# A change to a kernel

A Trainium2 kernel in raw Bass. Each change is traced through the code before it is run; then its result is given, and at the end why.

## The inputs

The reference program's inputs, by name, type and shape:

~~~text
x: float32 [64, 64, 128]
ctx_1024: float32 [64, 64, 128]
mask_BxSx1_ff1: float32 [64, 64, 1]
mask_BxSx1024_bf0: bool [64, 64, 128]
mask_Bx1xSxS2_if1: int32 [64, 1, 64, 64]
mask_Bx1xSxS2_ik0: int32 [64, 1, 64, 64]
L0_xattn_content_bias: float32 [16, 64]
L0_xattn_position_bias: float32 [16, 64]
L0_xattn_Wq: float32 [128, 1024]
L0_xattn_Wk: float32 [128, 1024]
L0_xattn_Wv: float32 [128, 1024]
L0_xattn_Wr: float32 [128, 1024]
L0_xattn_Wo: float32 [1024, 128]
L0_xattn_ln1_g: float32 [128]
L0_xattn_ln1_b: float32 [128]
L0_xattn_W1: float32 [128, 512]
L0_xattn_b1: float32 [512]
L0_xattn_W2: float32 [512, 128]
L0_xattn_b2: float32 [128]
L0_xattn_ln2_g: float32 [128]
L0_xattn_ln2_b: float32 [128]
L1_xattn_msa_Wv: float32 [8, 8]
L1_xattn_msa_Wk: float32 [8, 8]
L1_xattn_msa_Wq: float32 [8, 8]
L1_xattn_msa_Wo: float32 [128, 128]
L1_xattn_msa_bo: float32 [128]
L1_xattn_ca_Wv: float32 [8, 8]
L1_xattn_ca_Wk: float32 [8, 8]
L1_xattn_ca_Wq: float32 [8, 8]
L1_xattn_ca_Wo: float32 [128, 128]
L1_xattn_ca_bo: float32 [128]
L1_xattn_ff_W1: float32 [512, 128]
L1_xattn_ff_b1: float32 [512]
L1_xattn_ff_W2: float32 [128, 512]
L1_xattn_ff_b2: float32 [128]
L1_xattn_ln1_g: float32 [128]
L1_xattn_ln1_b: float32 [128]
L1_xattn_ln2_g: float32 [128]
L1_xattn_ln2_b: float32 [128]
L1_xattn_ln3_g: float32 [128]
L1_xattn_ln3_b: float32 [128]
L2_xattn_Wt: float32 [128, 128]
L2_xattn_bt: float32 [128]
L2_xattn_Wv: float32 [128, 128]
L2_xattn_bv: float32 [128]
L2_xattn_Wg: float32 [128, 256]
L2_xattn_bg: float32 [128]
L2_xattn_gamma: float32 [128]
L2_xattn_beta: float32 [128]
L3_xattn_sa_ln_g: float32 [128]
L3_xattn_sa_ln_b: float32 [128]
L3_xattn_sa_in_w: float32 [384, 128]
L3_xattn_sa_in_b: float32 [384]
L3_xattn_sa_out_w: float32 [128, 128]
L3_xattn_sa_out_b: float32 [128]
L3_xattn_ca_q_ln_g: float32 [128]
L3_xattn_ca_q_ln_b: float32 [128]
L3_xattn_ca_kv_ln_g: float32 [128]
L3_xattn_ca_kv_ln_b: float32 [128]
L3_xattn_ca_in_w: float32 [384, 128]
L3_xattn_ca_in_b: float32 [384]
L3_xattn_ca_out_w: float32 [128, 128]
L3_xattn_ca_out_b: float32 [128]
L3_xattn_moe_ln_g: float32 [128]
L3_xattn_moe_ln_b: float32 [128]
L3_xattn_router_w: float32 [8, 128]
L3_xattn_router_b: float32 [8]
L3_xattn_e_fc1_w: float32 [8, 512, 128]
L3_xattn_e_fc1_b: float32 [8, 512]
L3_xattn_e_fc2_w: float32 [8, 128, 512]
L3_xattn_e_fc2_b: float32 [8, 128]
~~~

## The kernel

This version passes the check below. Parts that the changes do not touch are left out, as marked.

~~~python
from contextlib import ExitStack
import numpy as np
import concourse.bass as bass
from concourse import mybir
F32 = mybir.dt.float32
F32R = mybir.dt.float32r
BF16 = mybir.dt.bfloat16
U8 = mybir.dt.uint8
I32 = mybir.dt.int32
U32 = mybir.dt.uint32
ALU = mybir.AluOpType
ACT = mybir.ActivationFunctionType
AX = mybir.AxisListType
P = 128
S = 64
D = 128
H = 16
KL = 128
DK = 64
HD = D // H
FF = 512
FC = FF // P
NE = 8
QT = 4
EPS = 1e-5
MASKED = -1e20
LOWEST = -3e38
WORK = 13472
COLS = {}
# ... lines 30 to 35 left out
NCOLS = sum(n for _, n in COLS.values())
ROW = D + 2
ROWS = ("ln01_g", "ln01_b", "l0_b2", "ln02_g", "ln02_b", "msa_bo", "ln11_g", "ln11_b", "ca1_bo", "ln12_g",
        "ln12_b", "l1_b2", "ln13_g", "ln13_b", "l2_g", "l2_b", "sa_bo", "ca_bo", "misc", "plan")
def wait(e, sem, value):
    if not (isinstance(value, int) and value <= 0):
        e.wait_ge(sem, value)
def wait_alone(e, sem, value):
    wait(e, sem, value)
    e.nop(nofuse=True)
def opening(k):
    return isinstance(k, int) and k == -1
def walk(e, units, step):
    step(-1, 0, True, False, False)
    step(-1, 1, True, True, False)
    with e.Fori(0, units // 2 - 1) as k:
        step(k, 0, True, True, True)
        step(k, 1, True, True, True)
    step(units // 2 - 1, 0, False, True, True)
    step(units // 2 - 1, 1, False, False, True)
def walk_late(e, units, step):
    step(-1, 0, True, False, False, False)
    step(-1, 1, True, True, False, False)
    step(0, 0, True, True, True, False)
    step(0, 1, True, True, True, True)
    if units > 4:
        with e.Fori(1, units // 2 - 1) as k:
            step(k, 0, True, True, True, True)
            step(k, 1, True, True, True, True)
    step(units // 2 - 1, 0, False, True, True, True)
    step(units // 2 - 1, 1, False, False, True, True)
    step(units // 2, 0, False, False, False, True)
def build(nc, a, out):
    NB = a["x"].shape[0]
    NT = NB * S // P
    NQ = NT // QT
    NTOK = NB * S
    GROUP = QT * P
    NG = NE - 1 + 2 * NTOK // GROUP
    ctx = ExitStack()
    with ctx:
        def sb(name, shape, dt=F32):
            return ctx.enter_context(nc.sbuf_tensor("sb_" + name, shape, dt))
        sems = {}
        def sem(name):
            if name not in sems:
                sems[name] = ctx.enter_context(nc.semaphore("is_" + name))
            return sems[name]
        PS = ctx.enter_context(nc.psum_tensor("PS", [P, 8, 512], F32))
        X = sb("X", [P, NT, D])
# ... lines 86 to 120 left out
        with ExitStack() as first:
            QR_parts, tables, rel_bias, probs_area, probsT = (
                first.enter_context(nc.sbuf_tensor("sb_" + name, shape, dt))
# ... lines 124 to 131 left out
        def col(name):
            at, n = COLS[name]
            return cols[:, at:at + n]
        def row(name):
            if name in BASES:
                return bases[:, BASES.index(name), :]
            return rows[:, ROWS.index(name), :]
        BASES = ("ca1_base", "sa_base", "ca_base")
# ... lines 140 to 163 left out
        def meet(e, phase):
            e.drain().then_inc(sem("phase_done"), 1)
            e.wait_ge(sem("phase_done"), 5 * (phase + 1))
        def moments_vector(e, kind, count, source, stats, moments, tiles):
            wait_alone(e, sem(kind + "_moments_kept"), count - 1)
            for t in range(tiles):
                ins = e.bn_stats(stats[:, t], source(t))
            ins.then_inc(sem(kind + "_stats"), 1)
            wait_alone(e, sem(kind + "_stats"), count)
            for t in range(tiles):
                ins = e.bn_aggr(moments[:, t], stats[:, t])
            ins.then_inc(sem(kind + "_moments"), 1)
        def inv_std_pool(e, kind, count, moments, var_eps, mean, inv_std, t0, tiles):
            wait_alone(e, sem(kind + "_moments"), count)
            e.tensor_scalar(var_eps[:, 0:tiles], moments[:, 0:tiles, 1], EPS, None, ALU.add)\
                .then_inc(sem(kind + "_var_eps"), 1)
            e.tensor_tensor(mean[:, bass.ds(t0, tiles)], moments[:, 0:tiles, 0], zeros[:, 0:tiles], ALU.add)
            wait_alone(e, sem(kind + "_var_eps"), count)
            e.tensor_tensor(inv_std[:, bass.ds(t0, tiles)], var_eps[:, 0:tiles], half_power[:, 0:tiles], ALU.pow)\
                .then_inc(sem(kind + "_moments_kept"), 1)
# ... lines 184 to 188 left out
        def x_moments_vector(e, phase, count, t0, tiles):
            moments_vector(e, "x", x_before[phase] + count, lambda t: X[:, bass.ds(t0 + t, 1)].rearrange("p a d -> p (a d)"),
                           next_stats, next_moments, tiles)
        def x_inv_std_pool(e, phase, count, t0, tiles):
            inv_std_pool(e, "x", x_before[phase] + count, next_moments, next_var_eps, tile_mean, tile_inv_std, t0, tiles)
        QK, VO = (tables[:, i] for i in range(2))
# ... lines 195 to 221 left out
        mask8 = ctx.enter_context(nc.sbuf_tensor("mask8", [S, 2, 2, KL], U8))
        mask_bias = ctx.enter_context(nc.sbuf_tensor("mask_bias", [S, 2, 2, KL], BF16))
        expert_halves = nc.dram_tensor("expert_halves", [2 * NE, P, 2 * FF], F32, kind="Internal").ap()
        expert_rows = nc.dram_tensor("expert_rows", [(NE + 1) * NTOK, ROW], F32, kind="Internal").ap()
        expert_outs = nc.dram_tensor("expert_outs", [2 * NTOK + GROUP, D], F32, kind="Internal").ap()
        scratch = nc.dram_tensor("rel_scratch", [2, H, S * (KL + 1)], F32, kind="Internal").ap()
        SCALE0 = float(DK) ** -0.5
        ctx_in, x_in = a["ctx"], a["x"]
        def use_head(m):
            return m if isinstance(m, int) and m < 2 else 9 * m
        def use_rel(m, g):
            return 2 + g if isinstance(m, int) and m == 0 else 9 * m + 1 + g
        def use_qk(m, g):
            return use_rel(m, g) + 4
        def kept_head(m):
            return m if isinstance(m, int) and m < 2 else 5 * m
        def kept_rel(m, g):
            return 2 + g if isinstance(m, int) and m == 0 else 5 * m + 1 + g
        def l0_sync(e, c):
            def load_tokens(u, m):
                e.dma_start(kv_in[0:S, u], ctx_in[bass.ds(2 * m, 2)].rearrange("b s d -> s b d"))\
                    .then_inc(sem(f"l0_kv_loaded{u}"), 16)
                e.dma_start(kv_in[S:P, u], x_in[bass.ds(2 * m, 2)].rearrange("b s d -> s b d"))\
                    .then_inc(sem(f"l0_kv_loaded{u}"), 16)
                e.dma_start(mask8[:, u], a["mask0"][bass.ds(2 * m, 2)].rearrange("b s k -> s b k"))\
                    .then_inc(sem(f"l0_mask_loaded{u}"), 16)
# ... lines 248 to 256 left out
            def shift_relative(m):
                wait_alone(e, sem("l0_rel_kept"), kept_rel(m, 3) + 1)
                wait_alone(e, sem("l0_rel_read"), 32 * m)
                for b in range(2):
                    e.dma_start(scratch[b].rearrange("h (q c) -> q h c", q=S), rel_sb[S * b:S * b + S])\
                        .then_inc(sem("l0_rel_written"), 16)
                wait_alone(e, sem("l0_rel_written"), 32 * m + 32)
                wait_alone(e, sem("l0_rows_done"), 4 * m)
                for hh in range(2):
                    src = scratch[:, :, S:S + S * KL].rearrange("b (n two) (q k) -> two q (b n) k", two=2, q=S)
                    e.dma_start(rel_shifted[S * hh:S * hh + S].rearrange("p b n k -> p (b n) k"), src[hh])\
                        .then_inc(sem("l0_rel_read"), 16)
            def step(k, u, head, front, back):
                n = 2 * k + u
                m = n + 2
                if head and not opening(k):
                    wait_alone(e, sem("l0_kv_kept"), m - 1)
                    wait_alone(e, sem("l0_projected"), use_qk(m - 1, 0))
                    wait_alone(e, sem("l0_mask_ready"), m - 1)
                    load_tokens(u, m)
                if front:
                    shift_relative(n + 1)
# ... lines 279 to 294 left out
            def fetch_expert(k):
                e.dma_start(e_raw[:, :], a["e_W"][bass.ds(k, 1)].rearrange("a p c -> p (a c)"))\
                    .then_inc(sem("expert_loaded"), 16)
            def split_expert(k):
                wait_alone(e, sem("expert_loaded"), 16 * k + 16)
                e.tensor_tensor(e_halves[:, 0], e_raw[:, :], zeros[:, 0:1].to_broadcast([P, FF]), ALU.add)\
                    .then_inc(sem("expert_split"), 1)
                wait_alone(e, sem("expert_split"), 2 * k + 1)
                e.tensor_tensor(e_halves[:, 1], e_raw[:, :], e_halves[:, 0].bitcast(F32), ALU.subtract)\
                    .then_inc(sem("expert_split"), 1)
            def store_expert(k):
                wait_alone(e, sem("expert_split"), 2 * k + 2)
                e.dma_start(expert_halves[bass.ds(k, 1)].rearrange("a p c -> p (a c)"),
                            e_halves[:, :, :].bitcast(F32).rearrange("p a c -> p (a c)"))\
                    .then_inc(sem("expert_stored"), 16)
# ... lines 310 to 333 left out
            def bank():
                n = used[0]
                used[0] += 1
                wait(e, sem("l0_table_drained"), n - 1)
                return PS[:, n % 2]
# ... lines 339 to 379 left out
                def drained(j):
                    if j == 0:
                        wait(e, sem("l0_pkvT_kept"), 4 * n)
                    elif j == 1:
                        wait(e, sem("l0_out_added"), n)
                    elif j < 6:
                        e.wait_ge(sem("l0_probsT_kept"), 4 * n + j - 1)
                    else:
                        e.wait_ge(sem("l0_pkvT_kept"), 4 * n + j - 5)
                    return PS[:, 2 + (u + j) % 2]
                def transpose_probs(b):
                    e.wait_ge(sem("l0_probs_ready"), 2 * n + b + 1)
                    for g in range(2):
                        o = drained(2 * b + g)
                        for i in range(4):
                            ins = e.transpose(o[:, i * P:i * P + P], probs[:, u, b, 4 * g + i], ident[:, :])
                        ins.then_inc(sem("l0_context_done"), 1)
# ... lines 397 to 440 left out
            def transpose_kv(k, u, m):
                e.wait_ge(sem(f"l0_kv_loaded{u}"), 32 * (k + 2))
                if not opening(k):
                    e.wait_ge(sem("l0_qk_kept"), 4 * (m - 1) + 3)
                for b in range(2):
                    ins = e.transpose(PS[:, u, b * P:b * P + P], kv_in[:, u, b], ident[:, :])
                ins.then_inc(sem("l0_projected"), 1)
# ... lines 448 to 479 left out
            def keep_kvT(m, u):
                e.wait_ge(sem("l0_projected"), use_head(m) + 1)
                wait(e, sem("l0_scores_done"), 4 * (m - 1))
                transposed = PS[:, u, 0:2 * KL].rearrange("p (b a k) -> p a b k", b=2, a=2)
                e.tensor_copy(kvT[:, u], transposed)
                e.tensor_copy(own_hi[:, u].rearrange("p (b k) -> p b k", b=2), transposed[:, 1])\
                    .then_inc(sem("l0_rel_kept"), 1)
                e.wait_ge(sem("l0_rel_kept"), kept_head(m) + 1)
                e.tensor_tensor(own_lo[:, u].rearrange("p (b k) -> p b k", b=2), kvT[:, u, 1],
                                own_hi[:, u].bitcast(F32).rearrange("p (b k) -> p b k", b=2), ALU.subtract)\
                    .then_inc(sem("l0_own_split"), 1)
# ... lines 491 to 496 left out
                def normalise(b):
                    e.wait_ge(sem("l0_exp_done"), 2 * n + b + 1)
                    e.reciprocal(row_inv[:, u, b], row_sum[:, u, b]).then_inc(sem("l0_inv_ready"), 1)
                    e.wait_ge(sem("l0_inv_ready"), 2 * n + b + 1)
                    e.tensor_tensor(probs[:, u, b], probs[:, u, b],
                                    row_inv[:, u, b].unsqueeze(2).to_broadcast([P, 8, KL]), ALU.mult)\
                        .then_inc(sem("l0_probs_ready"), 1)
# ... lines 504 to 597 left out
        mask_int = ctx.enter_context(nc.sbuf_tensor("mask_int", [P, 2, S], I32))
        att_mask = ctx.enter_context(nc.sbuf_tensor("att_mask", [P, 2, S], BF16))
        SCALE1, SCALE3 = float(D) ** -0.5, float(HD) ** -0.5
        ATT = [
# ... lines 602 to 610 left out
        def tile(t):
            return X[:, bass.ds(t, 1)].rearrange("p a d -> p (a d)")
        BLANKS = NE * NTOK // NT
        def blank_rows(e, at):
            e.dma_start(expert_rows[bass.ds(at, BLANKS)].rearrange("(r p n) c -> p r (n c)", n=QT, p=P),
                        blank[:, :, :].rearrange("p n c -> p (n c)").unsqueeze(1)
                        .to_broadcast([P, BLANKS // GROUP, QT * ROW]))\
                .then_inc(sem("rows_blank"), 16)
# ... lines 619 to 681 left out
            def transpose_probs(n, u, j):
                e.wait_ge(sem("att_exp_done"), 2 * n + j + 1)
                wait(e, sem("att_probsT_kept"), 2 * n + j - 1)
                for i in range(4):
                    ins = e.transpose(PS[:, 4 + j, i * P:i * P + P], att_probs[:, u, 8 * j + 2 * i:8 * j + 2 * i + 2],
                                      ident[:, :])
                ins.then_inc(sem("att_probsT_done"), 1)
# ... lines 689 to 828 left out
                def exponent(j):
                    m, v = n + 1, 1 - u
                    e.wait_ge(sem("att_shifted"), 2 * m + j + 1)
                    e.activation(att_probs[:, v, 8 * j:8 * j + 8], att_probs[:, v, 8 * j:8 * j + 8], ACT.Exp,
                                 scale=c["scale"]).then_inc(sem("att_exp_done"), 1)
# ... lines 834 to 886 left out
        def tiles(m):
            return X[:, bass.ds(QT * m, QT)]
# ... lines 889 to 917 left out
        def quad_transpose_tensor(e, base, k, u):
            m = base + 2 * k + u + 2
            e.wait_ge(sem("quad_normed"), m + 1)
            wait(e, sem("quad_T_kept"), m)
            for t in range(QT):
                ins = e.transpose(PS[:, 0, P * t:P * t + P], q_tok[:, u, t], ident[:, :])
            ins.then_inc(sem("quad_transposed"), 1)
# ... lines 925 to 937 left out
        def quad_split_pool(e, base, split_base, k, u):
            m = 2 * k + u + 2
            e.wait_ge(sem("quad_T_kept"), base + m + 1)
            e.tensor_tensor(qT_lo[:, u], qT[:, u], qT_hi[:, u].bitcast(F32), ALU.subtract)\
                .then_inc(sem("quad_T_split"), 1)
        def product_in_parts(e, o, left, right):
            for i, (l, r) in enumerate(((0, 0), (0, 1), (1, 0))):
                ins = e.matmul(o, left[l], right[r], start=(i == 0), stop=(i == 2))
            return ins
        ff_h = carve((2, FC, QT * P), quad_end)
        FFN = [dict(i=0, q=0, w1=w_l0ff1, w2=w_l0ff2, b1="l0_b1", b2="l0_b2", norm=("ln01_g", "ln01_b"), masked=True),
# ... lines 949 to 954 left out
            def step(k, u, head, front, back):
                if head:
                    m = 2 * k + u + 2
                    e.wait_ge(sem("quad_normed"), c["q"] * NQ + m + 1)
                    e.tensor_tensor(tiles(m), q_tok[:, u], row(c["b2"]).unsqueeze(1).to_broadcast([P, QT, D]), ALU.add)\
                        .then_inc(sem("ff_base_ready"), 1)
                    quad_split_pool(e, c["q"] * NQ, c["i"] * NQ, k, u)
                if back:
                    n = 2 * k + u
                    x_inv_std_pool(e, f"ff{c['i']}", n + 1, QT * n, QT)
# ... lines 965 to 990 left out
            def step(k, u, head, front, back):
                n = c["i"] * NQ + 2 * k + u
                if head:
                    quad_norm_vector(e, base, k, u, c["norm"], c["masked"], sem("ff_base_ready"))
                if back:
                    e.wait_ge(sem("ff_out_done"), n + 1)
                    e.wait_ge(sem("ff_base_ready"), n + 1)
                    xs = tiles(n - c["i"] * NQ)
                    e.tensor_tensor(xs, xs, PS[:, 5 + u].rearrange("p (t d) -> p t d", t=QT), ALU.add)\
                        .then_inc(sem("ff_added"), 1)
                    wait_alone(e, sem("ff_added"), n + 1)
                    x_moments_vector(e, f"ff{c['i']}", n - c["i"] * NQ + 1, QT * (n - c["i"] * NQ), QT)
# ... lines 1003 to 1005 left out
            def step(k, u, head, front, back):
                n = c["i"] * NQ + 2 * k + u
                if head:
                    wait(e, sem("ff_h_done"), FC * (n + 1))
                    quad_keep_scalar(e, c["q"] * NQ, k, u)
                if front:
                    m, v = n + 1, 1 - u
                    wait(e, sem("ff_out_done"), m - 1)
                    for f in range(FC):
                        e.wait_ge(sem("ff_h_done"), FC * m + f + 1)
                        e.activation(ff_h[:, v, f], PS[:, 1 + f], ACT.Relu, bias=col(c["b1"])[:, f:f + 1])\
                            .then_inc(sem("ff_h_ready"), 1)
            walk(e, NQ, step)
        NBU = QT * P // S
# ... lines 1020 to 1040 left out
        LQ = 2
# ... lines 1042 to 1235 left out
        MAX_ROW = (NE + 1) * NTOK - GROUP
        ROUTING = ("logits", "top", "gap", "top_at", "at_f", "den", "hits", "gate0", "both", "gate1", "both_sum",
                   "carry", "place", "picked", "slots_f", "slots")
        def routed(name, quads):
            if isinstance(quads, int) and quads <= 0:
                return 0
            return len(ROUTING) * (quads - 1) + ROUTING.index(name) + 1
# ... lines 1243 to 1245 left out
            e.wait_ge(sem("rows_blank"), 16 * (NT + NTOK // BLANKS))
            def step(k, u, head, front, back):
                n = 2 * k + u
                m, v = n + 1, 1 - u
                if head:
                    if not opening(k):
                        wait_alone(e, sem(f"rows_scattered{u}"), 128 * (k + 1))
                    e.tensor_copy(rows_out[:, u, :, :, D].bitcast(U32),
                                  ids[:, 0:2 * NT].rearrange("p (i t) -> p i t", i=2)[:, :, bass.ds(QT * (n + 2), QT)])\
                        .then_inc(sem("rows_numbered"), 1)
                if front:
                    e.wait_ge(sem("routing"), routed("gap", m + 1))
                    wait(e, sem("routing"), routed("gate1", m))
                    e.tensor_tensor(gap_exp, euler, gap, ALU.pow).then_inc(sem("moe_gap_exp"), 1)
                    wait_alone(e, sem("rows_numbered"), m + 1)
                    wait_alone(e, sem("rows_doubled"), m + 1)
                    wait_alone(e, sem("routing"), routed("gate1", m + 1))
                    wait_alone(e, sem("routing"), routed("slots", m + 1))
                    for i in range(2):
                        for t in range(QT):
                            e.indirect_dma_start(
                                out=expert_rows, out_offset=bass.IndirectOffsetOnAxis(ap=slots[:, v, i, t:t + 1], axis=0),
                                in_=rows_out[:, v, i, t], in_offset=None).then_inc(sem(f"rows_scattered{v}"), 16)
            walk(e, NQ, step)
            for u in range(2):
                e.wait_ge(sem(f"rows_scattered{u}"), 128 * NQ // 2)
        def route_tensor(e, c):
            def step(k, u, head, front, back):
                n = 2 * k + u
                m, v = n + 1, 1 - u
                if front:
                    e.wait_ge(sem("moe_hT_kept"), m + 1)
                    wait(e, sem("routing"), routed("logits", m))
                    for t in range(QT):
                        ins = e.matmul(PS[:, 1, NE * t:NE * t + NE], h_T[:, v, P * t:P * t + P], w_router[:, :],
                                       start=True, stop=True)
                    ins.then_inc(sem("moe_logits_done"), 1)
                if head:
                    e.wait_ge(sem("moe_normed"), n + 3)
                    wait(e, sem("moe_hT_kept"), n + 2)
                    for t in range(QT):
                        ins = e.transpose(PS[:, 0, P * t:P * t + P], rows_out[:, u, 0, t, 0:D], ident[:, :])
                    ins.then_inc(sem("moe_transposed"), 1)
                if front:
                    e.wait_ge(sem("routing"), routed("both", m + 1))
                    wait(e, sem("routing"), routed("carry", m))
                    wait(e, sem("routing"), routed("place", m))
                    o = PS[:, 2, 0:QT * NE]
                    e.matmul(o, before_tok[:, :], both[:, v].rearrange("p t x -> p (t x)"), start=True, stop=False,
                             skip_group_check=True)
                    for t in range(QT - 1):
                        e.matmul(o[:, NE * (t + 1):].rearrange("p (t x) -> p t x", x=NE), all_ones,
                                 both[:, v, t].unsqueeze(1).to_broadcast([P, QT - 1 - t, NE]), start=False, stop=False,
                                 skip_group_check=True)
                    e.matmul(o.rearrange("p (t x) -> p t x", x=NE), all_ones,
                             carry[:, v].unsqueeze(1).to_broadcast([P, QT, NE]), start=False, stop=True,
                             skip_group_check=True).then_inc(sem("moe_prefix_done"), 1)
            e.wait_ge(sem("moe_ones"), 1)
            walk(e, NQ, step)
            e.wait_ge(sem("routing"), routed("carry", NQ))
            e.matmul(PS[:, 3, 0:NE], all_ones, carry[:, NQ % 2], start=True, stop=True).then_inc(sem("moe_counted"), 1)
        def route_vector(e, c):
            misc = row("misc")
            each = lambda x: x.unsqueeze(2).to_broadcast([P, QT, NE])
            e.memset(all_ones, 1.0)
            e.memset(carry[:, 0], 0.0).then_inc(sem("moe_ones"), 1)
            e.wait_ge(sem("moe_ones"), 1)
            def step(k, u, head, front, back):
                n = 2 * k + u
                m, v = n + 1, 1 - u
                if head:
                    if not opening(k):
                        wait_alone(e, sem(f"rows_scattered{u}"), 128 * (k + 1))
                        wait_alone(e, sem("moe_transposed"), n + 1)
                    for t in range(QT):
                        at = bass.ds(QT * (n + 2) + t, 1)
                        ins = e.tensor_scalar(rows_out[:, u, 0, t, 0:D], X[:, at].rearrange("p a d -> p (a d)"),
                                              tile_mean[:, at], tile_inv_std[:, at], ALU.subtract, ALU.mult)
                    ins.then_inc(sem("moe_normed"), 1)
                if front:
                    e.wait_ge(sem("moe_logits_done"), m + 1)
                    e.tensor_tensor(logits, PS[:, 1, 0:QT * NE].rearrange("p (t x) -> p t x", t=QT),
                                    misc[:, 0:NE].unsqueeze(1).to_broadcast([P, QT, NE]), ALU.add)\
                        .then_inc(sem("routing"), 1)
                    wait_alone(e, sem("routing"), routed("logits", m + 1))
                    for t in range(QT):
                        ins = e.max(top[:, t], logits[:, t])
                    ins.then_inc(sem("routing"), 1)
                    e.wait_ge(sem("routing"), routed("top", m + 1))
                    e.tensor_tensor(gap, top[:, :, 1], top[:, :, 0], ALU.subtract).then_inc(sem("routing"), 1)
                    for t in range(QT):
                        ins = e.max_index(top_at[:, t], top[:, t], logits[:, t])
                    ins.then_inc(sem("routing"), 1)
                    e.wait_ge(sem("routing"), routed("top_at", m + 1))
                    e.tensor_copy(top_at_f, top_at[:, :, 0:2].rearrange("p t i -> p i t")).then_inc(sem("routing"), 1)
                    e.wait_ge(sem("moe_gap_exp"), m + 1)
                    e.tensor_scalar(gap_den, gap_exp, 1.0, None, ALU.add).then_inc(sem("routing"), 1)
                    e.wait_ge(sem("routing"), routed("at_f", m + 1))
                    for i in range(2):
                        ins = e.tensor_tensor(hit[:, i], misc[:, NE:2 * NE].unsqueeze(1).to_broadcast([P, QT, NE]),
                                              each(top_at_f[:, i]), ALU.is_equal)
                    ins.then_inc(sem("routing"), 1)
                    e.wait_ge(sem("routing"), routed("den", m + 1))
                    e.reciprocal(rows_out[:, v, 0, :, D + 1], gap_den).then_inc(sem("routing"), 1)
                    e.wait_ge(sem("routing"), routed("hits", m + 1))
                    wait(e, sem("moe_prefix_done"), m - 1)
                    e.tensor_tensor(both[:, v], hit[:, 0], hit[:, 1], ALU.add).then_inc(sem("routing"), 1)
                    e.wait_ge(sem("routing"), routed("gate0", m + 1))
                    e.tensor_tensor(rows_out[:, v, 1, :, D + 1], gap_exp, rows_out[:, v, 0, :, D + 1], ALU.mult)\
                        .then_inc(sem("routing"), 1)
                    e.wait_ge(sem("routing"), routed("both", m + 1))
                    e.tensor_reduce(both_sum, both[:, v].rearrange("p t x -> p x t"), AX.X, ALU.add)\
                        .then_inc(sem("routing"), 1)
                    e.wait_ge(sem("routing"), routed("both_sum", m + 1))
                    wait(e, sem("moe_prefix_done"), m)
                    e.tensor_tensor(carry[:, 1 - v], carry[:, v], both_sum, ALU.add).then_inc(sem("routing"), 1)
                    e.wait_ge(sem("moe_prefix_done"), m + 1)
                    e.tensor_tensor(place, PS[:, 2, 0:QT * NE].rearrange("p (t x) -> p t x", t=QT),
                                    misc[:, 2 * NE:3 * NE].unsqueeze(1).to_broadcast([P, QT, NE]), ALU.add)\
                        .then_inc(sem("routing"), 1)
                    e.wait_ge(sem("routing"), routed("place", m + 1))
                    for i in range(2):
                        ins = e.tensor_tensor(picked[:, i], hit[:, i], place, ALU.mult)
                    ins.then_inc(sem("routing"), 1)
                    e.wait_ge(sem("routing"), routed("picked", m + 1))
                    e.tensor_reduce(slots_f, picked, AX.X, ALU.add).then_inc(sem("routing"), 1)
                    e.wait_ge(sem("routing"), routed("slots_f", m + 1))
                    e.tensor_copy(slots[:, v], slots_f).then_inc(sem("routing"), 1)
            walk(e, NQ, step)
            made = [0]
            def planned(ins):
                made[0] += 1
                ins.then_inc(sem("moe_plan"), 1)
                e.wait_ge(sem("moe_plan"), made[0])
            table = row("plan")
            sizes, numbers = table[:, 0:NE], table[:, NE:NE + NG]
            e.wait_ge(sem("moe_counted"), 1)
            planned(e.tensor_copy(n_rows, PS[:, 3, 0:NE]))
            planned(e.tensor_tensor(filled, n_rows.unsqueeze(2).to_broadcast([P, NE, NE]),
                                    sizes.unsqueeze(1).to_broadcast([P, NE, NE]), ALU.is_gt))
            planned(e.tensor_reduce(n_groups, filled, AX.X, ALU.add))
            planned(e.tensor_tensor(upto, n_groups.unsqueeze(1).to_broadcast([P, NE, NE]),
                                    table[:, D // 2:D // 2 + NE * NE].rearrange("p (a b) -> p a b", a=NE), ALU.mult))
            planned(e.tensor_reduce(groups_upto, upto, AX.X, ALU.add))
            planned(e.tensor_tensor(past, groups_upto.unsqueeze(1).to_broadcast([P, NG, NE]),
                                    numbers.unsqueeze(2).to_broadcast([P, NG, NE]), ALU.is_le))
            planned(e.tensor_tensor(past_groups, past, n_groups.unsqueeze(1).to_broadcast([P, NG, NE]), ALU.mult))
            planned(e.tensor_reduce(at_expert, past, AX.X, ALU.add))
            planned(e.tensor_reduce(first_group, past_groups, AX.X, ALU.add))
            planned(e.tensor_tensor(at_group, numbers, first_group, ALU.subtract))
            planned(e.tensor_scalar(group_row, at_expert, float(NTOK // GROUP), None, ALU.mult))
            planned(e.tensor_tensor(at_group, at_group, group_row, ALU.add))
            planned(e.tensor_scalar(plan[:, 0], at_group, float(GROUP), None, ALU.mult))
            planned(e.tensor_scalar(plan[:, 1], at_expert, float(NE - 1), None, ALU.min))
        def route_scalar(e, c):
            def step(k, u, head, front, back):
                m = 2 * k + u + 2
                if head:
                    e.wait_ge(sem("moe_transposed"), m + 1)
                    wait(e, sem("moe_logits_done"), m - 1)
                    e.activation(h_T[:, u], PS[:, 0], ACT.Identity, bias=col("moe_b"), scale=col("moe_g"))\
                        .then_inc(sem("moe_hT_kept"), 1)
                    if not opening(k):
                        wait_alone(e, sem(f"rows_scattered{u}"), 128 * (k + 1))
                    e.activation(rows_out[:, u, 1, :, 0:D], rows_out[:, u, 0, :, 0:D], ACT.Copy)\
                        .then_inc(sem("rows_doubled"), 1)
            walk(e, NQ, step)
        RB, BB = 6, 4
        rows_in = carve((RB, QT, ROW), quad_end)
        g_T = carve((2, QT * P))
        h_full = carve((FC, QT * P))
        y_T = carve((2, QT * P))
        y_rows = carve((2, QT, D))
        e_bias = carve((BB, FC + 1))
        x_hi, x_lo = qT_parts
        h_hi, h_lo = h_parts
        def returned(i, j):
            return h_parts[i][:, j // 2, 2 * (j % 2):2 * (j % 2) + 2].bitcast(F32)\
                .rearrange("p a (t d) -> p (a t) d", d=D)
        def moe_sync(e, c):
            def load_rows(s):
                wait_alone(e, sem("moe_returned"), 16 * QT * (s - RB + 1))
                r = e.value_load(plan[0:1, 0, s:s + 1], min_val=0, max_val=MAX_ROW)
                e.dma_start(rows_in[:, s % RB], expert_rows[bass.ds(r, GROUP)].rearrange("(p t) c -> p t c", p=P))\
                    .then_inc(sem(f"moe_rows_loaded{s % 4}"), 16)
            def load_weights(s, i):
                if i == 0:
                    wait_alone(e, sem("moe_h_done"), FC * (s - 1))
                    wait_alone(e, sem("moe_y_kept"), s - BB + 1)
                else:
                    wait_alone(e, sem("moe_down_done"), s - 1)
                x = e.value_load(plan[0:1, 1, s:s + 1], min_val=0, max_val=NE - 1)
                e.dma_start((w_up, w_down)[i][:, s % 2].bitcast(F32).rearrange("p a c -> p (a c)"),
                            expert_halves[bass.ds(2 * x + i, 1)].rearrange("a p c -> p (a c)"))\
                    .then_inc(sem(f"moe_{('up', 'down')[i]}_loaded{s % 2}"), 16)
                if i == 0:
                    e.dma_start(e_bias[:, s % BB], a["e_bias"][bass.ds(x, 1)].rearrange("a p c -> p (a c)"))\
                        .then_inc(sem(f"moe_up_loaded{s % 2}"), 16)
            load_rows(0)
            load_weights(0, 0)
            for s in range(NG):
                if s + 1 < NG:
                    load_rows(s + 1)
                    load_weights(s + 1, 0)
                load_weights(s, 1)
            e.wait_ge(sem("moe_returned"), 16 * QT * NG)
            e.wait_ge(sem("moe_down_done"), NG)
            for j in range(4):
                for i in range(2):
                    e.dma_start(returned(i, j), expert_outs[bass.ds(i * NTOK + j * NTOK // 4, NTOK // 4)]
                                .rearrange("(t p) d -> p t d", p=P)).then_inc(sem(f"moe_rows_loaded{j}"), 16)
            for j in range(4):
                e.wait_ge(sem("moe_mixed"), 2 * j + 2)
                e.dma_start(out.rearrange("(t b) s d -> (b s) t d", b=2)[:, NT // 4 * j:NT // 4 * (j + 1)],
                            X[:, NT // 4 * j:NT // 4 * (j + 1)]).then_inc(sem("out_written"), 16)
        def moe_tensor(e, c):
            for s in range(-1, NG + 2):
                u = s % 2
                if s + 1 < NG:
                    g = s + 1
                    e.wait_ge(sem(f"moe_rows_loaded{g % 4}"), 16 * (g // 4 + 1))
                    wait(e, sem("moe_x_kept"), g)
                    for t in range(QT):
                        ins = e.transpose(PS[:, 0, P * t:P * t + P], rows_in[:, g % RB, t, 0:D], ident[:, :])
                    ins.then_inc(sem("moe_x_transposed"), 1)
                if 0 <= s < NG:
                    e.wait_ge(sem(f"moe_up_loaded{u}"), 32 * (s // 2 + 1))
                    e.wait_ge(sem("moe_x_split"), s + 1)
                    for f in range(FC):
                        wait(e, sem("moe_h_ready"), FC * (s - 1) + f + 1)
                        product_in_parts(e, PS[:, 1 + f], [w_up[:, u, i, P * f:P * f + P] for i in range(2)],
                                         (x_hi[:, u], x_lo[:, u])).then_inc(sem("moe_h_done"), 1)
                if 0 <= s - 2 < NG:
                    g = s - 2
                    e.wait_ge(sem("moe_y_kept"), g + 1)
                    wait(e, sem("moe_y_ready"), g)
                    for t in range(QT):
                        ins = e.transpose(PS[:, 7, P * t:P * t + P], y_T[:, u, P * t:P * t + P], ident[:, :])
                    ins.then_inc(sem("moe_y_transposed"), 1)
                if 0 <= s - 1 < NG:
                    g, v = s - 1, 1 - u
                    e.wait_ge(sem(f"moe_down_loaded{v}"), 16 * (g // 2 + 1))
                    wait(e, sem("moe_y_kept"), g - 1)
                    for f in range(FC):
                        e.wait_ge(sem("moe_h_split"), FC * g + f + 1)
                        for j, (l, r) in enumerate(((0, 0), (0, 1), (1, 0))):
                            ins = e.matmul(PS[:, 5 + v], w_down[:, v, l, P * f:P * f + P], h_parts[r][:, v, f],
                                           start=(f == j == 0), stop=(f == FC - 1 and j == 2))
                    ins.then_inc(sem("moe_down_done"), 1)
        def moe_scalar(e, c):
            for s in range(-1, NG + 2):
                u = s % 2
                if s + 1 < NG:
                    g, v = s + 1, 1 - u
                    e.wait_ge(sem("moe_x_transposed"), g + 1)
                    wait(e, sem("moe_x_split"), g - 1)
                    e.activation(g_T[:, v], PS[:, 0], ACT.Identity, bias=col("moe_b"), scale=col("moe_g"))
                    wait(e, sem("moe_h_done"), FC * (g - 1))
                    e.activation(x_hi[:, v], PS[:, 0], ACT.Identity, bias=col("moe_b"), scale=col("moe_g"))\
                        .then_inc(sem("moe_x_kept"), 1)
                if 0 <= s < NG:
                    e.wait_ge(sem(f"moe_up_loaded{u}"), 32 * (s // 2 + 1))
                    for f in range(FC):
                        e.wait_ge(sem("moe_h_done"), FC * s + f + 1)
                        wait(e, sem("moe_h_split"), FC * (s - 1) + f + 1)
                        e.activation(h_full[:, f], PS[:, 1 + f], ACT.Gelu, bias=e_bias[:, s % BB, f:f + 1])\
                            .then_inc(sem("moe_h_ready"), 1)
                if 0 <= s - 2 < NG:
                    g = s - 2
                    e.wait_ge(sem("moe_y_transposed"), g + 1)
                    wait_alone(e, sem("moe_returned"), 16 * QT * (g - 1))
                    for t in range(QT):
                        ins = e.activation(y_rows[:, u, t], PS[:, 7, P * t:P * t + P], ACT.Copy,
                                           scale=rows_in[:, g % RB, t, D + 1:ROW])
                    ins.then_inc(sem("moe_y_ready"), 1)
                if 0 <= s - 1 < NG:
                    g, v = s - 1, 1 - u
                    e.wait_ge(sem("moe_down_done"), g + 1)
                    wait(e, sem("moe_y_transposed"), g - 1)
                    e.activation(y_T[:, v], PS[:, 5 + v], ACT.Identity, bias=e_bias[:, g % BB, FC:FC + 1])\
                        .then_inc(sem("moe_y_kept"), 1)
        def moe_vector(e, c):
            for s in range(-1, NG):
                u = s % 2
                if s + 1 < NG:
                    g, v = s + 1, (s + 1) % 2
                    e.wait_ge(sem("moe_x_kept"), g + 1)
                    wait(e, sem("moe_h_done"), FC * (g - 1))
                    e.tensor_tensor(x_lo[:, v], g_T[:, v], x_hi[:, v].bitcast(F32), ALU.subtract)\
                        .then_inc(sem("moe_x_split"), 1)
                if 0 <= s < NG:
                    wait(e, sem("moe_down_done"), s - 1)
                    for f in range(FC):
                        e.wait_ge(sem("moe_h_ready"), FC * s + f + 1)
                        e.tensor_copy(h_hi[:, u, f], h_full[:, f]).then_inc(sem("moe_h_rounded"), 1)
                        e.wait_ge(sem("moe_h_rounded"), FC * s + f + 1)
                        e.tensor_tensor(h_lo[:, u, f], h_full[:, f], h_hi[:, u, f].bitcast(F32), ALU.subtract)\
                            .then_inc(sem("moe_h_split"), 1)
            for j in range(4):
                e.wait_ge(sem(f"moe_rows_loaded{j}"), 16 * ((NG - j + 3) // 4) + 32)
                xs = X[:, NT // 4 * j:NT // 4 * (j + 1)]
                for i in range(2):
                    wait(e, sem("moe_mixed"), 2 * j + i)
                    e.tensor_tensor(xs, xs, returned(i, j), ALU.add).then_inc(sem("moe_mixed"), 1)
        def moe_pool(e, c):
            for g in range(NG):
                e.wait_ge(sem("moe_y_ready"), g + 1)
                wait_alone(e, sem("moe_returned"), 16 * QT * g)
                for t in range(QT):
                    e.indirect_dma_start(
                        out=expert_outs, out_offset=bass.IndirectOffsetOnAxis(
                            ap=rows_in[:, g % RB, t, D:D + 1].bitcast(U32), axis=0),
                        in_=y_rows[:, g % 2, t], in_offset=None).then_inc(sem("moe_returned"), 16)
        L0 = dict(sync=l0_sync, gpsimd=l0_pool, tensor=l0_tensor, vector=l0_vector, scalar=l0_scalar)
        AT = dict(sync=att_sync, gpsimd=att_pool, tensor=att_tensor, vector=att_vector, scalar=att_scalar)
        FN = dict(gpsimd=ff_pool, tensor=ff_tensor, vector=ff_vector, scalar=ff_scalar)
        L2 = dict(gpsimd=l2_pool, tensor=l2_tensor, vector=l2_vector, scalar=l2_scalar)
        ROUTE = dict(gpsimd=route_pool, tensor=route_tensor, vector=route_vector, scalar=route_scalar)
        MOE = dict(sync=moe_sync, gpsimd=moe_pool, tensor=moe_tensor, vector=moe_vector, scalar=moe_scalar)
        PHASES = [(L0, None), (FN, FFN[0]), (AT, ATT[0]), (AT, ATT[1]), (FN, FFN[1]), (L2, None), (AT, ATT[2]),
                  (AT, ATT[3]), (ROUTE, None), (MOE, None)]
        block = ctx.enter_context(nc.Block())
        @block.sync
        def _(e):
            for n, (kind, c) in enumerate(PHASES):
                if "sync" in kind:
                    kind["sync"](e, c)
                meet(e, n + 1)
            e.wait_ge(sem("out_written"), 64)
        @block.gpsimd
        def _(e):
            for n, (kind, c) in enumerate(PHASES):
                if "gpsimd" in kind:
                    kind["gpsimd"](e, c)
                meet(e, n + 1)
        @block.tensor
        def _(e):
            for n, (kind, c) in enumerate(PHASES):
                kind["tensor"](e, c)
                meet(e, n + 1)
        @block.vector
        def _(e):
            for n, (kind, c) in enumerate(PHASES):
                kind["vector"](e, c)
                meet(e, n + 1)
        @block.scalar
        def _(e):
            for n, (kind, c) in enumerate(PHASES):
                kind["scalar"](e, c)
                meet(e, n + 1)
def lay_out(i):
    c = np.ascontiguousarray
    f = {k: np.asarray(v) for k, v in i.items()}
    T = {}
    NB = f["x"].shape[0]
    T["x"] = f["x"]
    T["ctx"] = f["ctx_1024"]
    T["token_mask"] = c(f["mask_BxSx1_ff1"].reshape(NB * S // P, P).T)
    T["mask0"] = f["mask_BxSx1024_bf0"]
    T["mask1"] = f["mask_Bx1xSxS2_ik0"].reshape(NB, S, S)
    T["mask2"] = f["mask_Bx1xSxS2_if1"].reshape(NB, S, S)
    L0, L1, L2, L3 = ({k[len(p):]: v for k, v in f.items() if k.startswith(p)}
                      for p in ("L0_xattn_", "L1_xattn_", "L2_xattn_", "L3_xattn_"))
    for n in ("Wq", "Wk", "Wv"):
        T[f"l0_{n}T"] = c(L0[n].reshape(D, H, DK).transpose(2, 1, 0))
    T["l0_Wr"] = L0["Wr"].reshape(D, H, DK)
    T["l0_Wo"] = c(L0["Wo"].reshape(H, DK, D).transpose(1, 0, 2))
    T["l0_cb"] = c(L0["content_bias"].T)
    T["l0_pb"] = c(L0["position_bias"].T)
    T["l0_W1"] = L0["W1"]
    T["l0_W2"] = c(L0["W2"].reshape(FC, P, D).transpose(1, 0, 2))
    T["l1_W1"] = c(L1["ff_W1"].T)
    T["l1_W2"] = c(L1["ff_W2"].T.reshape(FC, P, D).transpose(1, 0, 2))
    def blocks(w):
        o = np.zeros((D, D), np.float32)
        for h in range(H):
            o[HD * h:HD * h + HD, HD * h:HD * h + HD] = w.T
        return o
    for n, p in (("msa", "msa"), ("ca1", "ca")):
        T["w_" + n] = c(np.stack([blocks(L1[f"{p}_W{x}"]) for x in "qkv"], axis=1))
        T["wo_" + n] = c(L1[f"{p}_Wo"].T)
    for n in ("sa", "ca"):
        T["w_" + n] = c(L3[n + "_in_w"].reshape(3, D, D).transpose(2, 0, 1))
        T["wo_" + n] = c(L3[n + "_out_w"].T)
    T["l2_W"] = c(np.stack([L2["Wt"].T, L2["Wv"].T, L2["Wg"][:, :D].T, L2["Wg"][:, D:].T], axis=1))
    T["router"] = c(L3["router_w"].T)
    up = L3["e_fc1_w"].transpose(0, 2, 1)
    down = L3["e_fc2_w"].reshape(NE, D, FC, P).transpose(0, 3, 2, 1).reshape(NE, P, FF)
    T["e_W"] = c(np.stack([up, down], axis=1).reshape(2 * NE, P, FF))
    T["e_bias"] = c(np.concatenate([L3["e_fc1_b"].reshape(NE, FC, P).transpose(0, 2, 1),
                                    L3["e_fc2_b"][:, :, None]], axis=2))
    T["before_tok"] = np.triu(np.ones((P, P), np.float32), 1)
    T["ids"] = c(np.arange(2 * NB * S + QT * P, dtype=np.uint32).reshape(-1, P).T)
    group = np.zeros((P, 4), np.float32)
    place = np.zeros((P, 4), np.float32)
    for p in range(P):
        group[p, p // 32] = 1
        place[p, p // HD % 4] = 1
    by_chunk = lambda b: b.reshape(-1, P).T
    vals = {"l0_b1": by_chunk(L0["b1"]), "l1_b1": by_chunk(L1["ff_b1"]), "bt": L2["bt"], "bv": L2["bv"],
            "bg": L2["bg"], "sa_g": L3["sa_ln_g"], "sa_b": L3["sa_ln_b"], "caq_g": L3["ca_q_ln_g"],
            "caq_b": L3["ca_q_ln_b"], "cakv_g": L3["ca_kv_ln_g"], "cakv_b": L3["ca_kv_ln_b"],
            "moe_g": L3["moe_ln_g"], "moe_b": L3["moe_ln_b"], "sa_bq": L3["sa_in_b"][:D],
            "sa_bk": L3["sa_in_b"][D:2 * D], "ca_bq": L3["ca_in_b"][:D], "ca_bk": L3["ca_in_b"][D:2 * D],
            "sa_bv": L3["sa_in_b"][2 * D:], "ca_bv": L3["ca_in_b"][2 * D:],
# ... lines 1651 to 1673 left out
def kernel(**inputs):
    import concourse.bacc as _bacc
    from concourse.bass_utils import run_bass_kernel_spmd as _run
    T = lay_out(inputs)
    nc = _bacc.Bacc("TRN2", target_bir_lowering=False, num_devices=1)
    a = {n: nc.dram_tensor(n, v.shape, mybir.dt.from_np(v.dtype), kind="ExternalInput").ap() for n, v in T.items()}
    out = nc.dram_tensor("out_0_dram", T["x"].shape, F32, kind="ExternalOutput").ap()
    build(nc, a, out)
    r = _run(nc, [T], core_ids=[0])
    return r.results[0]["out_0_dram"]
~~~

## The check

Each version is built for the chip and then run in the instruction-level simulator with its race detector on. The run must end, and the outputs must be finite and agree with the reference within bounds. A version can fail by a data race, a semaphore race, a deadlock, NaN or inf, wrong values, a read of memory that it has not written, or a refusal by the build. The simulator fills memory that was never written with NaN and refuses most reads of bytes that still belong to an earlier tile.

## Change 1, to the kernel above

~~~diff
--- before.py
+++ after.py
@@ -1443,11 +1443,16 @@
                         .then_inc(sem(f"moe_up_loaded{s % 2}"), 16)
             load_rows(0)
             load_weights(0, 0)
+            load_rows(1)
+            load_weights(0, 1)
+            load_rows(2)
             for s in range(NG):
                 if s + 1 < NG:
-                    load_rows(s + 1)
                     load_weights(s + 1, 0)
-                load_weights(s, 1)
+                if s + 3 < NG:
+                    load_rows(s + 3)
+                if s + 1 < NG:
+                    load_weights(s + 1, 1)
             e.wait_ge(sem("moe_returned"), 16 * QT * NG)
             e.wait_ge(sem("moe_down_done"), NG)
             for j in range(4):
~~~

### Trace

1. The diff, hunk by hunk, all inside `moe_sync`.
 - Prologue: adds `load_rows(1)`, `load_weights(0, 1)`, `load_rows(2)` after `load_rows(0)`, `load_weights(0, 0)`. This touches rows_in slots 1 and 2, w_down[:, 0], and semaphores moe_rows_loaded1/2 and moe_down_loaded0.
 - Loop: `load_rows(s + 1)` becomes `load_rows(s + 3)`, placed after `load_weights(s + 1, 0)`. This touches rows_in[(s+3) % 6] and moe_rows_loaded{(s+3) % 4}.
 - Loop: `load_weights(s, 1)` becomes `load_weights(s + 1, 1)` under `s + 1 < NG`. This touches w_down[:, (s+1) % 2] and moe_down_loaded.

2. Is each load issued exactly once, with its group order kept? Rows: 0, 1, 2, then s+3 for s=0..NG-4, giving 3..NG-1. Up: 0, then 1..NG-1. Down: 0, then 1..NG-1. The last trip, s=NG-1, issues nothing. NG is 7 + 2*NTOK/512, so it exceeds 3. Semaphore totals are unchanged, and the vector's final value `16 * ((NG - j + 3) // 4) + 32` still equals the rows loads on residue j plus the two returned loads.

3. Can rows_in be overwritten while in use? RB=6. `wait_alone(e, sem("moe_returned"), 16 * QT * (s - RB + 1))` for rows 6 asks for 64, so group 0 has been scattered. In general rows g asks for groups up to g-6, exactly the former holder of the slot. The scatter follows `moe_y_ready`, which follows the scalar's read of column D+1 and, through the chain, the transpose. The scatter offsets are read by DMAs whose full increments are counted. Rows 0..5 take six different slots. Closed by that wait.

4. Four rows semaphores now serve a deeper lookahead. Can rows g+4 increment moe_rows_loaded{g%4} while the tensor still waits for g at `16 * (g // 4 + 1)`? The returned wait alone asks for -64 at g=0 and 0 at g=1 and is skipped there, so it does not close this. Rows g+4 is issued at trip s=g+1, after `load_weights(g + 2, 0)`, whose first wait is `moe_h_done >= FC * (g + 1)`. That needs group g's up products, which follow moe_x_split g+1, then moe_x_kept, then the transpose of g, then the tensor's rows wait. First instance: rows 4 at s=1 follows h_done >= 4, so group 0's load has landed. Middle: rows 9 at s=6 follows h_done >= 24, group 5 finished. Closed by the up load standing before the rows load. The Trainium skill's DMA page warns that two DMAs in flight on one semaphore can fill each other's count; here the pair is never in flight together.

5. w_down reuse: down(s+1) waits `moe_down_done >= s`, so group s-1, the previous holder of that half, is multiplied. down(1) at s=0 has value 0 and its half is unused by this phase; `meet` separates earlier phases. For moe_down_loaded, the tensor's wait for s-1 precedes down_done s, hence the next increment on it. Closed.

6. w_up and e_bias: up(s+1) still waits h_done >= 4s and `moe_y_kept >= s - 2`. The e_bias slot (s+1)%4 was group s-3's, whose y_T is kept. The scalar's up_loaded wait for s-1 may execute late, but its value was already reached before the tensor could raise h_done to 4s.

7. Deadlock: sync is in program order, so could a wait need a load behind it? Before trip s, issued are up 0..s, rows 0..s+2, down 0..s.
 - up(s+1): h_done of s-1 needs rows s, up s-1 and downs at most s-3. All present.
 - rows(s+3): returned of s-3 comes after scalar iteration s-1, needing y transpose of s-3 in tensor iteration s-1, rows s and up s-1. Present.
 - down(s+1): down_done of s-1 is in tensor iteration s, which first transposes s+1, multiplies up s and transposes y of s-2. It needs rows s+1, up s and down s-1. Present.
 Trip 0: all values are at most 0. Trip 1: h_done 4, then returned -64 skipped, then down_done 1, needing rows 2, up 1 and down 0; all issued. Trip 3: up(4) h_done 12, y_kept 1; rows 6 returned 64; down(4) down_done 3, needing rows 4, up 3 and down 2. No cycle.

8. Data sources: plan, expert_rows and expert_halves are complete before `meet` ends the route phase; the earlier loads stay inside MOE. The final `returned` loads still follow returned 16*QT*NG and down_done NG. How `carve` places buffers is left out; declarations did not change. Operands and value_load ranges are the same forms.

9. Weighing: no fault was found. The riskiest access is rows g+4 on the shared modulo-4 semaphore, closed by the h_done wait of up(g+2) just before it. The forecast is a pass.

Verdict before the run: it passes the check (chance of passing: 94 in 100).

### Result

The version passed the check. It also gave the right result on a Trainium2 chip.

## Why change 1 passed

A near version failed with a semaphore race:

~~~text
SemaphoreRace: SP (I-556) increments semaphore 127:is_moe_rows_loaded0 from 16 to 32 and is not ordered after PE (I-6603)'s wait for it >= 16, which can be met by SP (I-412) (incremented it to 16) and also by this update: on hardware the wait may pass after either.
~~~

From that version to this one:

~~~diff
--- before.py
+++ after.py
@@ -1448,8 +1448,9 @@
             load_rows(2)
             for s in range(NG):
+                if s + 1 < NG:
+                    load_weights(s + 1, 0)
                 if s + 3 < NG:
                     load_rows(s + 3)
                 if s + 1 < NG:
-                    load_weights(s + 1, 0)
                     load_weights(s + 1, 1)
             e.wait_ge(sem("moe_returned"), 16 * QT * NG)
~~~

The riskiest place is `moe_rows_loaded{s % 4}`, shared by groups g and g+4 now that rows are fetched three trips ahead. Rows g+4 is issued at trip s = g+1. Its own wait, `wait_alone(e, sem("moe_returned"), 16 * QT * (s - RB + 1))`, asks for 64*(g-1), which for rows 4 and 5 is -64 and 0 and so is skipped.

Just before it stands `load_weights(s + 1, 0)`, here group g+2. Its `wait_alone(e, sem("moe_h_done"), FC * (s - 1))` asks for 4*(g+1), meaning group g's up products are finished. These follow `moe_x_split`, `moe_x_kept`, the transposes and PE's rows wait for g. So rows g+4 cannot add to the semaphore before that wait has passed.

The near version issues `load_rows(s + 3)` first. At s=1, the waits nearest before rows 4 are those of up(1), with values 0 and -2, of down(1), with value 0, and its own, with value -64; all are skipped, as are those of the loads before them. Its increment of `is_moe_rows_loaded0` from 16 to 32 is therefore ordered neither after PE's wait for >= 16, group 0's, as the message says, nor after the increment from rows 0 that this wait counts. The ordering comes from the code. The rule that a later increment must not be able to meet an earlier wait in place of the increments it counts comes from the message, and the Trainium skill's DMA page gives the related danger of two in-flight DMAs on one semaphore.

The trace in hindsight. The forecast was right. Step 4 decided it: it saw that the returned wait does not close the first loads and found the `moe_h_done` wait placed before the rows load, with rows 4 after 4 and rows 9 after 24, both correct on recount. Step 7's trips 1 and 3 also recount correctly, and the completed simulator run and the correct chip run bear out its finding of no cycle. Step 6 leaves the scalar's `moe_up_loaded` wait unordered against the later load but notes that its value has already been reached; that is enough, because the later increment is ordered after the increments that the wait counts. Step 8 leans on `carve`, which is partly left out, for buffer placement.

To carry over. When loads are issued further ahead on semaphores shared modulo a small number, find the wait that puts load g+4 after the consumer's wait for g or after the increments which that wait counts, and check that it still stands before that load in the issuing queue, especially on first trips where waits with values of 0 or less are skipped.
